# A change to a kernel

A Trainium2 kernel in raw Bass. Each change is traced through the code before it is run; then its result is given, and at the end why.

## The inputs

From the reference program:

~~~python
kernel_name = 'mk_prb_d2_jaxref_r8_4bf721'
~~~

The reference program's inputs, by name, type and shape:

~~~text
L0_attn_x: float32 [2, 1024, 512]
L0_attn_Wqkv: float32 [512, 384]
L0_attn_bqkv: float32 [384]
L0_attn_Wo: float32 [128, 512]
L0_attn_bo: float32 [512]
L0_ffn_W_res: float32 [16, 512]
L0_ffn_W_pre: float32 [4, 512]
L0_ffn_W_post: float32 [4, 512]
L0_ffn_H_res_base: float32 [4, 4]
L0_ffn_H_pre_base: float32 [4]
L0_ffn_H_post_base: float32 [4]
L0_ffn_gate: float32 [1]
L0_ffn_W_branch: float32 [128, 128]
L1_attn_Wq: float32 [4096, 512]
L1_attn_Wk_down: float32 [256, 512]
L1_attn_Wv_down: float32 [256, 512]
L1_attn_Wk_up: float32 [1024, 256]
L1_attn_Wv_up: float32 [1024, 256]
L1_attn_Wo: float32 [512, 4096]
L1_ffn_weight: float32 [512, 512]
L1_ffn_lora_A: float32 [8, 512, 16]
L1_ffn_lora_B: float32 [8, 16, 512]
L1_ffn_gw1: float32 [32, 512]
L1_ffn_gb1: float32 [32]
L1_ffn_ln_gamma: float32 [32]
L1_ffn_ln_beta: float32 [32]
L1_ffn_gw2: float32 [8, 32]
L1_ffn_gb2: float32 [8]
~~~

## The kernel

This version passes the check below. Parts that the changes do not touch are left out, as marked.

~~~python
from contextlib import ExitStack
import numpy as np
import concourse.bass as bass
from concourse import mybir
F32 = mybir.dt.float32
F32R = mybir.dt.float32r
BF16 = mybir.dt.bfloat16
ALU = mybir.AluOpType
ACT = mybir.ActivationFunctionType
AX = mybir.AxisListType
P = 128
B, S, HID = 2, 1024, 512
N = B * S
NT = N // P
TB = S // P
CH = HID // P
D = 128
LN_EPS = 1e-5
RMS_EPS = 1.1920929e-07
NS = 4
# ... lines 21 to 27 left out
HEADS, KV_HEADS = 32, 8
REP = HEADS // KV_HEADS
LAT = D // 4
LATW = KV_HEADS * LAT
LC = LATW // P
KVW = KV_HEADS * D
EXP, TOPK, RANK = 8, 2, 16
# ... lines 35 to 40 left out
KV_SLOTS, UPS = 4, 32
class Shared:
    def __init__(self, nc):
        self.nc, self.own, self.cleared = nc, [], []
    def semaphore(self, name):
        self.own.append(self.nc.alloc_semaphore(name))
        return self.own[-1]
# ... lines 48 to 54 left out
XT, WQ, WO, REST, SCALING, KEPT = 34, 66, 82, 98, 202, 204
def placed(nc, name, kb, shape, dt=F32):
    return nc.alloc_sbuf_tensor_at(name, shape, dt, offset=BASE + int(kb * 1024))
class Column:
    def __init__(self, nc, kb, end):
        self.nc, self.at, self.end = nc, kb, end
    def __call__(self, name, shape, dt=F32):
        kb = self.at
        bytes_ = (2 if dt == BF16 else 4) * int(np.prod(shape[1:]))
        self.at += -(-bytes_ // 32) * 32 / 1024
        assert self.at <= self.end, (name, self.at, self.end)
        return placed(self.nc, name, kb, shape, dt)
# ... lines 67 to 73 left out
def f32(ap):
    return ap.bitcast(F32)
# ... lines 76 to 87 left out
def layer0_project(nc, a, m, bank):
    with ExitStack() as ctx:
        def sem(name):
            return m.semaphore(name)
# ... lines 92 to 98 left out
        sb = Column(nc, 196, SCALING)
        small = sb("small0", [P, SMALL0])
        bqkv, zbase, bo = small[:, 0:3], small[:, 3:3 + NLOG], small[:, 3 + NLOG:SMALL0]
        st = sb("st0", [P, NT, 6])
        mv = sb("mv0", [P, NT, 2])
        rstd = sb("rstd0", [P, NT])
        rms = sb("rms0", [P, NT])
        tmpv = sb("tmpv0", [P, 2, NT])
        mhalf = sb("mhalf0", [P, NT])
        bq = sb("bq0", [P, 1])
        vT = sb("vT0", [P, 512])
        xn, x1 = m.xn0, m.acc
        Z, K, T = m.sk_z, m.sk_k, m.mix
        x_in = [sem(f"a_x_in{n}") for n in range(4)]
        w_in, const, bq_ok = sem("a_w_in"), sem("a_const"), sem("a_bq")
        st_done, mv_done, var_eps, rstd_ok, xn_ok = sem("a_st"), sem("a_mv"), sem("a_var"), sem("a_rstd"), sem("a_xn")
# ... lines 115 to 122 left out
        TQ = 4
# ... lines 124 to 145 left out
        def _(pool):
# ... lines 147 to 153 left out
            def rstd_of(n):
                cols = slice(TQ * n, TQ * n + TQ)
# ... lines 156 to 159 left out
            def rms_of(half):
                cols = slice(TB * half, TB * half + TB)
# ... lines 162 to 196 left out
        def _(dve):
# ... lines 198 to 203 left out
            def stat(t):
                dve.bn_stats(st[:, t, :], x1[:, t, :]).then_inc(st_done, 1)
            def aggregate(n):
                for t in range(TQ * n, TQ * n + TQ):
                    dve.wait_ge(st_done, t + 1)
                    dve.bn_aggr(mv[:, t, :], st[:, t, :]).then_inc(mv_done, 1)
            def stats(n):
                dve.wait_ge(x_in[n], 16)
                for t in range(TQ * n, TQ * n + TQ):
                    stat(t)
                aggregate(n)
# ... lines 215 to 222 left out
            def low_xT(t):
                dve.wait_ge(xT_hi, t + 1)
                cols = slice(t * P, t * P + P)
# ... lines 226 to 344 left out
        def _(pe):
# ... lines 346 to 354 left out
            def product(bk, wh, wl, out, n):
                cols = slice(512 * n, 512 * n + 512)
# ... lines 357 to 420 left out
def layer0_mix(nc, a, m, bank, bank2):
    with ExitStack() as ctx:
        def sem(name):
            return m.semaphore(name)
        sb = Column(nc, 196, SCALING)
        UQ = 4
# ... lines 427 to 434 left out
        PT_SLOTS = 3
# ... lines 436 to 440 left out
        xn, x1 = m.xn0, m.acc
# ... lines 442 to 445 left out
        xp_ok, xp_mm, xpT_ok, y_mm, y_ok = (sem("b_" + n) for n in ("xp", "xpmm", "xpT", "ymm", "y"))
        s_mm, smax, p_exp, p_inv = (sem("b_" + n) for n in ("smm", "smax", "pexp", "pinv"))
# ... lines 448 to 453 stand in the diff
        BY_ACT, SHARE_SLOTS = range(TB - 3, TB), 8
        slots = placed(nc, "slots", XT, [P, SHARE_SLOTS, NS, D])
        def out_bank(t):
            return bank[(7, 6, 0, 1)[t % UQ] if t >= NT - UQ else 7 - t % 2][:]
        block = ctx.enter_context(nc.Block())
        @block.sync
        def _(sp):
# ... lines 461 to 465 left out
            for (_, low), src in zip(m.right[0], (m.gw1_s, m.la_s, m.lb_s, m.wf_s, m.dn_s)):
                sp.dma_start(f32(low[:]), src).then_inc(m.ffn_in, 16)
            sp.dma_start(m.xn_s, xn[:, TB:NT, :]).then_inc(later, 16)
            sp.wait_ge(y_ok, 4)
            sp.dma_start(m.y_s, y[:, TB:NT, :]).then_inc(m.y_stored, 16)
# ... lines 471 to 476 stand in the diff
                    for k in range(PARTS):
# ... lines 478 to 483 stand in the diff
            def after(ins):
                nonlocal done
# ... lines 486 to 514 left out
            def maximum(t):
                dve.wait_ge(s_mm, t + 1)
# ... lines 517 to 527 left out
            for t in range(UQ, NT):
                at = FIRST_MAX + PER_UNIT * (t // UQ - 1) + (2, 6, 10, 15)[t % UQ]
# ... lines 530 to 550 left out
            for k in range(PARTS):
                dve.wait_ge(factor_ok[k], 1 + HALVES)
# ... lines 553 to 559 left out
            mixes, at = 0, HALVES
            ready = {t: (x1_ok, t + 1) for t in range(TB)}
            for tiles in ((0, 1), (2, 3, 4)):
                for j in range(NS + 1):
                    for t in tiles:
# ... lines 565 to 567 left out
                        for i in range(NS):
                            into = x1[:, t, i * D:i * D + D]
                            dve.scalar_tensor_tensor(out=into, in0=xn[:, t, j * D:(j + 1) * D] if j < NS else y[:, t, :],
                                                     scalar=T[:, t, i, j:j + 1] if j < NS else rw[:, t, 1, i:i + 1], in1=into,
                                                     op0=ALU.mult, op1=ALU.add).then_inc(mixed, 1)
                        mixes += NS
                        ready[t] = mixed, mixes
                        for step, unit_tile in between.pop(at, ()):
                            step(unit_tile)
                        at += 1
# ... lines 578 to 587 stand in the diff
            act.activation(lcol[:], col[:], ACT.Ln).then_inc(logs_ok, 1)
            act.wait_ge(z_ok, 1)
            act.activation(K[:], Z[:], ACT.Exp).then_inc(k_ok, 1)
# ... lines 591 to 594 left out
            def share(t):
                if t == 0:
                    act.wait_ge(chain, RW_DONE)
                if t >= UQ:
                    act.wait_ge(xp_mm, t // UQ)
# ... lines 600 to 602 left out
            def turn_xp(n):
                act.wait_ge(xp_mm, n + 1)
                act.activation(y[:, UQ * n:UQ * n + UQ, :].rearrange("p t d -> p (t d)"), bank[0 if n < UNITS - 1 else 5][:], ACT.Copy).then_inc(xpT_ok, 1)
            def take_y(n):
                act.wait_ge(y_mm, n + 1)
                act.activation(y[:, UQ * n:UQ * n + UQ, :].rearrange("p t d -> p (t d)"), bank[1 if n < UNITS - 1 else 5][:], ACT.Copy).then_inc(y_ok, 1)
# ... lines 609 to 618 left out
            def weight_high(high, low):
                act.activation(high, f32(low), ACT.Copy).then_inc(m.ffn_hi, 1)
            for unit in range(UNITS + 1):
                for qt in range(UQ):
                    if unit:
                        if qt == 0 and unit < UNITS:
                            take_y(unit - 1)
                        for j in TURNS[qt]:
                            n = TB * (unit - 1) + j
                            act.wait_ge(t_mm, n + 1)
                            if n >= PT_SLOTS:
                                act.wait_ge(pv_mm, n - PT_SLOTS + 1)
# ... lines 631 to 633 left out
                        if qt == UQ - 1:
                            act.wait_ge(pv_mm, TB * unit)
# ... lines 636 to 661 left out
        def _(pe):
# ... lines 663 to 675 left out
            def scores(t):
# ... lines 677 to 681 left out
                last.then_inc(s_mm, 1)
# ... lines 683 to 687 left out
            for unit in range(UNITS + 1):
                bp = (unit - 1) * UQ // TB
                for qt in range(UQ):
# ... lines 691 to 693 left out
                    if unit:
                        def turn(j):
# ... lines 696 to 701 left out
                        if qt == 0:
# ... lines 703 to 706 left out
                            pe.wait_ge(p_exp, UQ * unit)
# ... lines 708 to 710 left out
                        for j in WEIGHS[qt]:
                            n = TB * (unit - 1) + j
                            pe.wait_ge(t_ok, n + 1)
                            if j == 0 and unit > 1:
                                pe.wait_ge(x1_ok, UQ * (unit - 1))
                            pe.matmul(bank[6][:], m.v0[:, bp * TB + j, :], pT[:, n % PT_SLOTS, :], start=j == 0,
                                      stop=j == TB - 1).then_inc(pv_mm, 1)
# ... lines 718 to 742 left out
def layer1_inputs(nc, a, m, bank, b):
    with ExitStack() as ctx:
        def sem(name):
            return m.semaphore(f"c{b}_{name}")
        def at(name, kb, shape, dt=F32):
            return placed(nc, f"{name}{b}", kb, shape, dt)
        first, final = b == 0, b == B - 1
        TQ, HALVES = 4, 2
        x1 = m.acc[:, TB * b:TB * b + TB, :]
# ... lines 752 to 758 stand in the diff
        tmpT = at("tmpT", 190, [P, S])
        tmpT_first = at("tmpT_first", 178, [P, S])
        dn_parts = tuple(x[:].rearrange("p c (g k e) -> p c g k e", g=KV_HEADS, k=2) for x in (dn_h, dn_l))
        col = Column(nc, 194, KEPT)
        sb = lambda name, shape, dt=F32: col(f"{name}{b}", shape, dt)
        small = sb("small1", [P, SMALL1])
        tw_h = [at(f"tw_h{i}_", 182 + 2 * i, [P, 512], F32R) for i in range(2)]
        tw = [x[:, 512 * k:512 * k + 512] for x in (tmpT_first, tmpT) for k in range(2)]
        if final:
            wexp = sb("wexp", [P, TQ, EXP, RANK])
# ... lines 769 to 776 stand in the diff
        gates, score, rev = sb("gates", [P, TB, EXP]), sb("score", [P, TB, EXP]), sb("rev", [P, TB, EXP])
        top, best, tg = sb("top", [P, TOPK, TB]), sb("best", [P, TB]), sb("tg", [P, TOPK, TB])
        hT_at = col.at
        hT = sb("hT", [GH, 512])
        tw_l = [at("tw_l_even", hT_at, [P, 512], F32R), at("tw_l_odd", h_at, [P, 512], F32R)]
        pick = m.pick[:, b]
        if first:
            bo, bo_in, bo_ok = sb("bo1", [P, HID]), sem("bo_in"), sem("bo_ok")
# ... lines 785 to 791 stand in the diff
        chain, hvar, hrstd, diff, ediff, cnt_mm = (sem(n) for n in ("chain", "hvar", "hrstd", "diff", "ediff", "cnt"))
        dn_mm, dn_hi, dn_ok = sem("dnmm"), sem("dnhi"), sem("dnok")
        kv_mm, kv_hi, kv_lo = sem("kvmm"), sem("kvhi"), sem("kvlo")
# ... lines 795 to 805 left out
        MAINS = 6
        SUMS = [("main", t) for t in range(MAINS)]
# ... lines 808 to 811 left out
        TOTAL = len(SUMS)
# ... lines 813 to 815 left out
        def _(sp):
            sp.dma_start(small[:], a["small1"]).then_inc(w_in, 16)
            if first:
                sp.dma_start(bo[:], a["small0"][:, 3 + NLOG:SMALL0]).then_inc(bo_in, 16)
                for kv in range(2):
                    sp.dma_start(f32(up_l[:, kv, :, :]), m.up_s[:, kv, :, :]).then_inc(p_in[kv], 16)
                sp.wait_ge(w_lo, 8)
                for k, (high, low) in enumerate(RIGHT):
                    sp.dma_start(m.parts[k][:, 0], f32(high[:])).then_inc(parts_out, 16)
                    sp.dma_start(m.parts[k][:, 1], f32(low[:])).then_inc(parts_out, 16)
                sp.wait_ge(w_lo, 16)
# ... lines 827 to 833 stand in the diff
                    sp.dma_start(f32(up[:]), m.up_parts[:, k]).then_inc(p_in[5], 16)
            if first:
                sp.wait_ge(lr_ok, HALVES)
                sp.dma_start(m.tmp_s, tmpT[:]).then_inc(spilled, 16)
            sp.wait_ge(dn_mm, len(downs))
            if first:
                sp.wait_ge(parts_out, 16 * 12)
            sp.dma_start(f32(m.wq[b][:, 1]), m.wq_s[0]).then_inc(m.wq_in[b], 16)
            if not first:
                sp.dma_start(tmpT_first[:], m.tmp_s).then_inc(tmp_in, 16)
            for w, (kind, i, n) in enumerate(ups):
                sp.wait_ge(kv_lo, w + 1)
                if kind == "k":
                    sp.dma_start(m.k_s[b * KV_HEADS + n, :, :, i * 512:i * 512 + 512], f32(st_kv[:, w % SLOTS])).then_inc(stored[w % SLOTS], 16)
# ... lines 848 to 876 stand in the diff
                for kv in range(2):
                    pool.wait_ge(p_in[kv], 16)
                    for c in range(LC):
                        for k in range(2):
                            ks = slice(512 * k, 512 * k + 512)
                            pool.tensor_tensor(up_h[:, kv, c, ks], f32(up_l[:, kv, c, ks]), m.zero[:].to_broadcast([P, 512]), ALU.add).then_inc(w_hi, 1)
                            pool.wait_ge(w_hi, 4 * kv + 2 * c + k + 1)
                            pool.tensor_tensor(up_l[:, kv, c, ks], f32(up_l[:, kv, c, ks]), f32(up_h[:, kv, c, ks]), ALU.subtract).then_inc(w_lo, 1)
                pool.wait_ge(bo_in, 16)
# ... lines 886 to 892 stand in the diff
        def latent_parts(d, bk):
            pr, n = downs[d]
            for half in range(2):
                for odd in range(2):
                    rows = slice(odd * 64, odd * 64 + 64)
                    cols = slice((2 * pr + half) * P + n * 64, (2 * pr + half) * P + n * 64 + 64)
                    src = bk[half * 64:half * 64 + 64, :].rearrange("p (t r q) -> p r q t", r=4, q=2)[:, :, odd, :]
# ... lines 900 to 914 stand in the diff
                dve.wait_ge(xT_hi, t + 1)
                cols = slice(t * P, t * P + P)
                dve.tensor_tensor(xT_l[:, :, cols], bank[t % 2][:].rearrange("p (c t) -> p c t", c=CH),
                                  f32(xT_h[:, :, cols]), ALU.subtract).then_inc(xT_lo, 1)
            def add_sum(p):
                kind, t = SUMS[p]
                x = m.acc[:, t, :] if kind == "lora" else x1[:, t, :]
                dve.wait_ge(main_mm, p + 1)
                dve.wait_ge(xn_ok, t + 1 if kind != "lora" else TB)
# ... lines 924 to 947 left out
            def gating():
                dve.wait_ge(h_ok, HALVES)
# ... lines 950 to 956 left out
                dve.tensor_scalar(hstat[:, 1, :], hstat[:, 1, :], 1.0 / GH, LN_EPS, ALU.mult, ALU.add).then_inc(hvar, 1)
# ... lines 958 to 960 left out
                dve.wait_ge(hrstd, 1)
# ... lines 962 to 994 left out
                yield
                after(dve.tensor_tensor(tg[:, 1, :], tg[:, 1, :], tg[:, 0, :], ALU.mult))
# ... lines 997 to 1004 stand in the diff
            def allow():
                dve.wait_ge(cnt_mm, 1)
                after(dve.tensor_scalar(m.allowed[:].rearrange("p k e -> p (k e)"), bank[MAIN_BANKS[0]][:, 0:TOPK * EXP], float(CAPACITY), ALPHA,
# ... lines 1008 to 1012 left out
            def weigh_low_rank(n):
# ... lines 1014 to 1016 left out
                if n == 2:
                    dve.wait_ge(lr_ok, HALVES)
                dve.tensor_tensor(tw[n], tw[n], bank[SHARE_BANK][:], ALU.mult).then_inc(tw_ok, 1)
            def low_rank_low(n):
                if n >= 2:
                    dve.wait_ge(main_mm, place_of["lora", TQ * (n - 2) + TQ - 1] + 1)
# ... lines 1023 to 1055 left out
            added = MAINS
# ... lines 1057 to 1079 left out
        def _(act):
# ... lines 1081 to 1096 left out
            def spread(n):
# ... lines 1098 to 1101 left out
                act.activation(wexp[:], src.unsqueeze(3).to_broadcast([P, TQ, EXP, RANK]), ACT.Copy).then_inc(wx_ok, 1)
            def low_rank_high(n):
                act.wait_ge(tw_ok, n + 1)
                if n >= 2:
                    act.wait_ge(main_mm, place_of["lora", TQ * (n - 2) + TQ - 1] + 1)
# ... lines 1107 to 1119 left out
            for w in range(len(ups)):
                slot = w % SLOTS
                act.wait_ge(kv_mm, w + 1)
# ... lines 1123 to 1135 left out
        def _(pe):
            def turn_x(t):
                pe.wait_ge(xn_ok, t + 1)
# ... lines 1139 to 1143 left out
            def sums(p):
                kind, t = SUMS[p]
                ts = slice(t * P, t * P + P)
                if p >= 2:
                    pe.wait_ge(main_ok, p - 1)
# ... lines 1149 to 1155 stand in the diff
                        pe.matmul(out, xT_h[:, c, ts], wf_l[:, c, :], start=False, stop=False)
                    pe.wait_ge(xT_lo, t + 1)
                    for c in range(CH):
                        last = pe.matmul(out, xT_l[:, c, ts], wf_h[:, c, :], start=False, stop=c == CH - 1 and kind == "main")
                if kind != "main":
                    tile = t if kind == "lora" else TB + t
                    n, cols = tile // TQ, slice(tile % TQ * P, tile % TQ * P + P)
                    pe.wait_ge(tw_lo, n + 1)
                    if tile == 0:
                        pe.wait_ge(p_in[2], 32)
                    last = mm3(pe, bank[MAIN_BANKS[p % 2]][:], [(tw_h[n % 2][:, cols], tw_l[n % 2][:, cols], lb_h[:], lb_l[:])], start=kind == "lora")
                last.then_inc(main_mm, 1)
            def count():
                pe.wait_ge(diff, 2)
                pe.matmul(bank[MAIN_BANKS[0]][:, 0:TOPK * EXP], m.ones[:], m.counts[:, 0], start=True, stop=True).then_inc(cnt_mm, 1)
# ... lines 1171 to 1177 left out
            def products(n):
                cols = slice(512 * n, 512 * n + 512)
# ... lines 1180 to 1183 left out
                elif first:
                    pe.wait_ge(w_lo, 6)
                else:
                    pe.wait_ge(p_in[0], 32)
                    pe.wait_ge(p_in[1], 32)
# ... lines 1189 to 1203 left out
            def down(d):
                pr, n = downs[d]
                if d == 0:
                    pe.wait_ge(w_lo, 7) if first else pe.wait_ge(p_in[4], 32)
# ... lines 1208 to 1215 left out
                mm3(pe, bank[DOWN_BANKS[d % 3]][:], [(w(dn_parts[0], c), w(dn_parts[1], c), x(xT_h, c), x(xT_l, c))
                                                     for c in range(CH)]).then_inc(dn_mm, 1)
            def up(w):
                kind, i, n = ups[w]
                if w == 0:
                    pe.wait_ge(dn_ok, len(downs))
                    pe.wait_ge(lr_ok, HALVES)
                    pe.wait_ge(h_ok, HALVES)
                    if not first:
                        pe.wait_ge(p_in[5], 32)
# ... lines 1226 to 1273 left out
def layer1_attention(nc, a, m, bank, bank2, out, b):
    with ExitStack() as ctx:
        def sem(name):
            return m.semaphore(f"{name}{b}")
        HALF = S // 2
        ITERS = KV_HEADS
        named = Column(nc, REST, KEPT)
        def sb(name, shape, dt=F32):
            return named(f"{name}{b}", shape, dt)
# ... lines 1283 to 1289 left out
        PT_SLOTS = 3
# ... lines 1291 to 1297 left out
        s_mm, s_max, p_exp, p_inv, p_ok, p_last = (sem("e_" + n) for n in ("s_mm", "s_max", "p_exp", "p_inv", "p_ok", "p_last"))
        t_mm, t_hi, t_lo, pv_mm = (sem("e_" + n) for n in ("t_mm", "t_hi", "t_lo", "pv_mm"))
        o_hi, o_lo, w_mm, x_add = (sem("e_" + n) for n in ("o_hi", "o_lo", "w_mm", "x_add"))
        stored, causal_ok, s_seen = sem("e_stored"), sem("e_causal"), sem("e_s_seen")
        mixes_later = b < B - 1
        if mixes_later:
            later_x, later_y, product = sb("later_x", [P, HID]), sb("later_y", [P, D]), sb("product", [P, NS, D])
            later_in, mixed = sem("e_later_in"), sem("e_mixed")
# ... lines 1306 to 1308 left out
            pauses = [("qparts", 0), ("qparts", 1), ("norm", 0, 3), ("qparts", 3), ("turn", 0, 3), ("turn", 1, 2), ("turn", 2, 2),
                      ("turn", 3, 2), ("turn", 3, 4), ("heads", 3), ("turn", 4, 0), ("turn", 4, 2), ("heads", 4), ("turn", 5, 0),
                      ("turn", 5, 2), ("heads", 5), ("turn", 6, 0), ("max", 7, 2), ("heads", 7), ("add", 7)]
            half_at = [(it, p) for it in range(mixing_from + 1)
                       for p in (pauses[5:] if it == recentred else pauses[:5] if it == mixing_from else pauses)]
            half_at = {where: half for half, where in enumerate(half_at)}
            assert len(half_at) == halves and half_at[recentred, pauses[5]] == 2 * LATER_CHUNK
# ... lines 1316 to 1321 stand in the diff
                            7: {0: (1, 1, 1), 2: (1, 1, 2), 3: (1, 1, 2), 4: (1, 1, 2)}}
            def factors(half):
                return half + (half >= 2 * LATER_CHUNK)
        QS = 2 * REP
        SC = TB * REP
        TILES = TB * (TB + 1) // 2
        T0, PV0, O0, X0 = 2, PT_SLOTS, 1, 1
# ... lines 1329 to 1333 left out
        def q_bank(k, first=False):
# ... lines 1335 to 1345 left out
        def steps(last):
# ... lines 1347 to 1388 left out
            for u in range(1, TB):
# ... lines 1390 to 1394 left out
                first, second = len(rest) // 3, len(rest) * 2 // 3
# ... lines 1396 to 1446 left out
        def _(sp):
# ... lines 1448 to 1453 left out
            def later_loads(t):
                if t:
                    sp.wait_ge(mixed, 2 * (NS + 1) * t)
                sp.dma_start(later_x[:], m.xn_s[:, t, :]).then_inc(later_in, 16)
                sp.dma_start(later_y[:], m.y_s[:, t, :]).then_inc(later_in, 16)
            def loads(it, g, mixed_now=()):
# ... lines 1460 to 1463 left out
                sp.wait_ge(pv_mm, it * TILES + (PV0 + first_tile(4)))
# ... lines 1465 to 1468 left out
                sp.wait_ge(s_mm, it * SC + SC)
                for k in (1, 0):
                    load(keys[:, k, :], keys_of(g, k)).then_inc(k_in, 16)
                sp.wait_ge(pv_mm, it * TILES + (PV0 + TILES))
# ... lines 1473 to 1478 left out
            for i in range(KV_SLOTS):
                sp.wait_ge(m.stored[b][i], 16 * (UPS // KV_SLOTS))
# ... lines 1481 to 1485 left out
            if b == B - 1:
                sp.dma_start(out[0].rearrange("(t p) c -> p t c", p=P), m.acc[:, 0:TB, :]).then_inc(stored, 16)
            if mixes_later:
                sp.wait_ge(m.y_stored, 16)
                later_loads(0)
            for it in range(ITERS - 1):
                loads(it, it + 1, tiles_of.get(it, ()) if mixes_later else ())
# ... lines 1493 to 1498 stand in the diff
                if b == B - 1:
                    sp.dma_start(out[b, i * P:i * P + P, :], m.acc[:, TB * b + i, :]).then_inc(stored, 16)
            if b == B - 1:
                sp.wait_ge(stored, 16 * (1 + TB))
        @block.gpsimd
        def _(pool):
            for i in range(KV_SLOTS):
                pool.wait_ge(m.stored[b][i], 16 * (UPS // KV_SLOTS))
# ... lines 1507 to 1511 left out
            pool.memset(free[:, 1:2], 0.0).then_inc(pv_mm, PV0)
            pool.memset(free[:, 2:3], 0.0).then_inc(o_lo, O0)
            pool.memset(free[:, 3:4], 0.0).then_inc(x_add, X0)
            def mixing(t):
                x = m.acc[:, TB * (b + 1) + t, :].rearrange("p (i c) -> p i c", i=NS)
                pool.wait_ge(later_in, 32 * (t + 1))
                for j in range(NS + 1):
# ... lines 1519 to 1521 left out
                    if n:
                        pool.wait_ge(mixed, n)
                    pool.tensor_tensor(product[:], stream.unsqueeze(1).to_broadcast([P, NS, D]),
                                       weight.unsqueeze(2).to_broadcast([P, NS, D]), ALU.mult).then_inc(mixed, 1)
                    pool.wait_ge(mixed, n + 1)
                    pool.tensor_tensor(x, x, product[:], ALU.add).then_inc(mixed, 1)
                    yield
            def body(it, last, beside=iter(())):
                for kind, *arg in steps(last):
# ... lines 1531 to 1536 left out
                    if kind == "norm" and arg[1] < REP - 1:
                        u, h = arg
                        p = probs[u % 2][:, h, 0:(TB - u) * P]
                        pool.wait_ge(p_inv, it * SC + (REP * u + h + 1))
# ... lines 1541 to 1560 left out
                    yield from mixing(t)
            if mixes_later:
                for it in range(ITERS):
# ... lines 1564 to 1569 stand in the diff
                body(ITERS - 1, True)
        @block.vector
        def _(dve):
            def query_low(k, n, first=False):
                h, cols = q_place(k)
# ... lines 1575 to 1589 left out
            def finish():
# ... lines 1591 to 1593 left out
                dve.wait_ge(share, 1)
                dve.tensor_tensor(T1, T1, over_cols(m.col1), ALU.mult).then_inc(share, 1)
                dve.wait_ge(share, 2)
# ... lines 1597 to 1602 stand in the diff
                    if mixes_later and (it, (kind, *arg)) in half_at:
# ... lines 1604 to 1609 stand in the diff
                        h = arg[1]
                        off, n, _ = columns(u)
                        dve.wait_ge(s_mm, it * SC + (REP * u + h + 1))
# ... lines 1613 to 1616 left out
                    elif kind == "norm":
                        h = arg[1]
                        dve.wait_ge(p_exp, it * SC + (REP * u + h + 1))
                        dve.reciprocal(rinv[:, u, h:h + 1], rsum[:, u, h:h + 1]).then_inc(p_inv, 1)
                        if h == REP - 1:
                            p = probs[u % 2][:, h, 0:(TB - u) * P]
                            dve.wait_ge(p_inv, it * SC + (REP * u + h + 1))
                            dve.tensor_scalar(p, p, rinv[:, u, h:h + 1], None, ALU.mult).then_inc(p_last, 1)
                    elif kind == "turn":
                        n = first_tile(u) + arg[1]
                        dve.wait_ge(t_hi, it * TILES + (n + 1))
# ... lines 1628 to 1649 left out
        def _(act):
            def query_high(k, n, first=False):
                h, cols = q_place(k)
                act.wait_ge(q_mm, n)
                act.activation(q[:, 0, h, cols], q_bank(k, first), ACT.Copy, scale=SCALE).then_inc(q_hi, 1)
            def body(it, last):
                for kind, *arg in steps(last):
                    u = arg[0]
                    if kind == "probs":
                        h = arg[1]
                        off, n, _ = columns(u)
                        act.wait_ge(s_max, it * SC + (REP * u + h + 1))
# ... lines 1662 to 1666 left out
                    elif kind == "turn":
                        n = first_tile(u) + arg[1]
                        act.wait_ge(pv_mm, it * TILES + (n + 1))
                        act.wait_ge(t_mm, it * TILES + (n + 1))
                        act.activation(pT[:, n % PT_SLOTS, 0, :], bank[T_BANK + n % 2], ACT.Copy).then_inc(t_hi, 1)
                    elif kind == "heads":
                        act.wait_ge(pv_mm, it * TILES + (PV0 + first_tile(u + 1)))
# ... lines 1674 to 1690 left out
        def _(pe):
            def queries(k, chunks, first=False):
                h, cols = q_place(k)
# ... lines 1694 to 1696 left out
            def body(it, last):
                for kind, *arg in steps(last):
                    u = arg[0]
                    if kind == "scores":
# ... lines 1701 to 1716 left out
                        ins.then_inc(s_mm, 1)
                    elif kind == "turn":
# ... lines 1719 to 1725 left out
                        pe.wait_ge(t_lo, it * TILES + (T0 + n - 1))
# ... lines 1727 to 1729 left out
                    elif kind == "weigh":
# ... lines 1731 to 1738 left out
                        pe.wait_ge(t_hi, it * TILES + (n + 1))
                        pe.matmul(bank[O_BANK], vals[:, 0, j, :], pT[:, n % PT_SLOTS, 0, :], start=k == 0, stop=False)
                        pe.matmul(bank[O_BANK], vals[:, 1, j, :], pT[:, n % PT_SLOTS, 0, :], start=False, stop=False)
                        pe.wait_ge(t_lo, it * TILES + (T0 + n + 1))
                        pe.matmul(bank[O_BANK], vals[:, 0, j, :], pT[:, n % PT_SLOTS, 1, :], start=False, stop=j == 0).then_inc(pv_mm, 1)
# ... lines 1744 to 1757 left out
                    elif kind == "query":
# ... lines 1759 to 1762 left out
                        elif u >= REP:
                            if u == REP:
                                pe.wait_ge(wq_ok, it * CH + 2 * CH)
                            pe.wait_ge(x_add, it * TB + (X0 + int(u) - 1))
                        if u < QS - 1:
                            queries(u, range(CH)).then_inc(q_mm, 1)
                        elif u == QS - 1:
                            queries(u, range(CH // 2))
                        else:
                            queries(int(u), range(CH // 2, CH)).then_inc(q_mm, 1)
            pe.wait_ge(wq_ok, CH)
            for k in range(REP):
                queries(REP + k, range(CH), True).then_inc(q_mm, 1)
# ... lines 1776 to 1778 left out
def program(nc, a, out):
    with ExitStack() as ctx:
# ... lines 1781 to 1784 left out
        m.acc = placed(nc, "acc", 0, [P, NT, HID])
        consts = Column(nc, 32, XT)
        m.ident, m.ones, m.zero = consts("ident", [P, P]), consts("ones", [P, P]), consts("zero", [P, 1])
        m.z1 = consts("later_z", [P, TB, NS, NS])
        m.sm1, m.row1, m.col1 = (consts(n, [P, TB, NS]) for n in ("later_sum", "later_row", "later_col"))
# ... lines 1790 to 1801 stand in the diff
        m.gw1_s, m.la_s, m.lb_s = internal("gw1_copy", (P, CH, P)), internal("la_copy", (P, CH, P)), internal("lb_copy", (P, HID))
        m.wf_s, m.dn_s = internal("wf_copy", (P, CH, HID)), internal("dn_copy", (P, CH, HID))
        m.up_s = internal("up_copy", (P, 2, LC, KVW))
        m.COPIES = 6 + 2 * KV_HEADS
        m.parts = [internal("gw1_parts", (P, 2, CH, P)), internal("la_parts", (P, 2, CH, P)), internal("lb_parts", (P, 2, HID)),
                   internal("wf_parts", (P, 2, CH, HID)), internal("dn_parts", (P, 2, CH, HID))]
        m.up_parts = internal("up_parts", (P, 2, 2, LC, KVW))
        m.k_s = internal("k_parts", (B * KV_HEADS, P, 2, S))
        m.v_s = internal("v_parts", (B, P, 2, TB, KV_HEADS, D))
# ... lines 1811 to 1816 stand in the diff
        m.xn0 = placed(nc, "xn0", 98, [P, NT, HID])
        m.q0, m.k0, m.v0 = placed(nc, "q0", 130, [P, N]), placed(nc, "k0", 138, [P, N]), placed(nc, "v0", 146, [P, NT, D])
        m.logits = placed(nc, "logits", 194, [P, NT, NLOG])
        m.xT, m.wq, m.wo, m.right = [], [], [], []
        for b in range(B):
# ... lines 1822 to 1828 stand in the diff
        layer0_project(nc, a, m, bank)
        m.end_stage()
        layer0_mix(nc, a, m, bank, bank2)
        m.end_stage()
        for b in range(B):
# ... lines 1834 to 1885 left out
~~~

## The check

Each version is built for the chip and then run in the instruction-level simulator with its race detector on. The run must end, and the outputs must be finite and agree with the reference within bounds. A version can fail by a data race, a semaphore race, a deadlock, NaN or inf, wrong values, a read of memory that it has not written, or a refusal by the build. The simulator fills memory that was never written with NaN and refuses most reads of bytes that still belong to an earlier tile.

## Change 1, to the kernel above

~~~diff
--- before.py
+++ after.py
@@ -448,6 +448,8 @@
         t_mm, t_ok, pv_mm = (sem("b_" + n) for n in ("tmm", "t", "pv"))
         o_ok, wo_mm, x1_ok, mixed = (sem("b_" + n) for n in ("o", "womm", "x1", "mixed"))
         part_ok, part_mm, added = sem("b_part"), sem("b_partmm"), sem("b_added")
+        st_done, mv_done, var_eps, half_ok = sem("b_st"), sem("b_mv"), sem("b_var"), sem("b_half")
+        stat, mv, veps, rstd, mhalf = m.stat[0], m.mv[0], m.veps[0], m.rstd[0], m.mhalf[0]
         RW_MAX, RW_DONE, GATE, LATER_HEAD = 2, 6, 9, 14
         TURNS, WEIGHS = ((0, 1, 2), (3, 4), (5, 6), (7,)), ((0,), (1, 2), (3, 4), (5, 6, 7))
         FIRST_MAX, PER_UNIT, HALVES = 7, 20, 2 * SINKHORN_ITERS - EARLY_HALVES
@@ -471,6 +473,7 @@
             sp.wait_ge(later, 16)
         @block.gpsimd
         def _(pool):
+            pool.memset(mhalf, -0.5).then_inc(half_ok, 1)
             pool.wait_ge(k_ok, 1)
             with pool.Fori(0, HALVES // 2) as it:
                 for half in range(2):
@@ -478,6 +481,13 @@
                         factor = wide_rows(part_of(row, k)) if half else wide_cols(part_of(col, k))
                         pool.wait_ge(factor_ok[k], it * 2 + (1 + half))
                         pool.tensor_tensor(part_of(T, k), part_of(K, k), factor, ALU.mult).then_inc(scaled[k], 1)
+            pool.wait_ge(half_ok, 1)
+            for n in range(TB // UQ):
+                cols = slice(UQ * n, UQ * n + UQ)
+                pool.wait_ge(mv_done, UQ * (n + 1))
+                pool.tensor_scalar(veps[:, cols], mv[:, cols, 1], 1.0, LN_EPS, ALU.mult, ALU.add).then_inc(var_eps, 1)
+                pool.wait_ge(var_eps, n + 1)
+                pool.tensor_tensor(rstd[:, cols], veps[:, cols], mhalf[:, cols], ALU.pow).then_inc(m.rstd_ok[0], 1)
         @block.vector
         def _(dve):
             done = 0
@@ -578,10 +588,26 @@
             assert not between, (at, between)
             for t in range(NT - UQ, NT):
                 add_heads(t)
+            def stats(*tiles):
+                for t in tiles:
+                    dve.bn_stats(stat[:, t, :], x1[:, t, :]).then_inc(st_done, 1)
+            def aggregate(*tiles):
+                for t in tiles:
+                    dve.wait_ge(st_done, t + 1)
+                    dve.bn_aggr(mv[:, t, :], stat[:, t, :]).then_inc(mv_done, 1)
             for n, t in enumerate(BY_ACT):
+                if t == TB - 1:
+                    dve.wait_ge(mixed, mixes)
+                    stats(*range(BY_ACT[0]))
+                    aggregate(*range(UQ))
                 dve.wait_ge(part_mm, (NS + 1) * (n + 1))
                 dve.wait_ge(x1_ok, t + 1)
                 dve.tensor_tensor(x1[:, t, :], x1[:, t, :], bank[2 + n][:], ALU.add).then_inc(added, 1)
+            dve.wait_ge(added, len(BY_ACT) - 1)
+            stats(*BY_ACT[:-1])
+            dve.wait_ge(added, len(BY_ACT))
+            stats(BY_ACT[-1])
+            aggregate(*range(UQ, TB))
         @block.scalar
         def _(act):
             act.activation(lrow[:], row[:], ACT.Ln).then_inc(logs_ok, 1)
@@ -752,7 +778,7 @@
         xT_h, xT_l = m.xT[b][:, 0], m.xT[b][:, 1]
         RIGHT = m.right[b]
         (gw1_h, gw1_l), (la_h, la_l), (lb_h, lb_l), (wf_h, wf_l), (dn_h, dn_l) = RIGHT
-        up_h, up_l = at("up_h", 98, [P, 2, LC, KVW], F32R), at("up_l", 114, [P, 2, LC, KVW], F32R)
+        up_h, up_l = at("up_h", 98 if first else WO, [P, 2, LC, KVW], F32R), at("up_l", 114, [P, 2, LC, KVW], F32R)
         cmp_h, cmp_l = at("cmp_h", 130, [P, 2 * LC, S], F32R), at("cmp_l", 146, [P, 2 * LC, S], F32R)
         SLOTS = KV_SLOTS
         xn, st_kv = at("xn1", 162, [P, TB, HID]), at("kv_out", 162, [P, SLOTS, 2, 512], F32R)
@@ -769,8 +795,7 @@
         gamma, beta = small[:, 0:GH], small[:, GH:2 * GH]
         gw2 = small[:, 2 * GH:2 * GH + EXP * GH].rearrange("p (e g) -> p e g", e=EXP)
         gb2, gb1 = small[:, SMALL1 - EXP - 1:SMALL1 - 1], small[0:GH, SMALL1 - 1:SMALL1]
-        stat, mv = sb("st1", [P, TB, 6]), sb("mv1", [P, TB, 2])
-        veps, rstd, mhalf = sb("veps1", [P, TB]), sb("rstd1", [P, TB]), sb("mhalf1", [P, TB])
+        mv, rstd, mhalf, rstd_ok = m.mv[b], m.rstd[b], m.mhalf[b], m.rstd_ok[b]
         h_at = col.at
         h, hs = sb("h", [P, TB, GH]), sb("hs", [P, TB, GH])
         hstat = sb("hstat", [P, 3, TB])
@@ -785,7 +810,7 @@
         w_in, const, w_lo, w_hi = sem("w_in"), sem("const"), sem("w_lo"), sem("w_hi")
         p_in = [sem(f"p_in{i}") for i in range(6)]
         parts_out = sem("parts_out")
-        st_done, mv_done, var_eps, rstd_ok, xn_ok = sem("st"), sem("mv"), sem("var"), sem("rstd"), sem("xn")
+        xn_ok = sem("xn")
         xT_mm, xT_hi, xT_lo = sem("xTmm"), sem("xThi"), sem("xTlo")
         h_mm, hT_ok, ht_mm, h_ok, lr_mm, lr_ok = (sem(n) for n in ("hmm", "hT", "htmm", "h", "lrmm", "lr"))
         main_mm, main_ok = sem("main"), sem("mainok")
@@ -827,7 +852,7 @@
                 for k, up in enumerate((up_h, up_l)):
                     sp.dma_start(m.up_parts[:, k], f32(up[:])).then_inc(parts_out, 16)
             else:
-                for k in (3, 0, 1, 4, 2):
+                for k in (0, 1, 4, 2):
                     for j, part in enumerate(RIGHT[k]):
                         sp.dma_start(f32(part[:]), m.parts[k][:, j]).then_inc(p_in[k], 16)
                 for k, up in enumerate((up_h, up_l)):
@@ -848,29 +873,25 @@
                 else:
                     dst = m.v_s[b, :, :, i, 4 * n:4 * n + 4, :].rearrange("p k g d -> p k (g d)")
                     sp.dma_start(dst, f32(st_kv[:, w % SLOTS])).then_inc(stored[w % SLOTS], 16)
-            sp.wait_ge(main_mm, TOTAL)
+            if first:
+                sp.wait_ge(main_mm, TOTAL)
+            else:
+                sp.wait_ge(kv_mm, UPS)
             sp.dma_start(f32(m.wo[b][:, 1]), m.wo_s[0]).then_inc(m.wo_in[b], 16)
             if first:
                 sp.wait_ge(parts_out, 16 * 12)
                 sp.wait_ge(spilled, 16)
         @block.gpsimd
         def _(pool):
-            pool.memset(mhalf[:], -0.5).then_inc(const, 1)
             for e in range(EXP):
                 pool.memset(rev[:, :, e:e + 1], float(EXP - e)).then_inc(const, 1)
-            pool.wait_ge(const, 1 + EXP)
+            pool.wait_ge(const, EXP)
             def split_low(high, low):
                 pool.tensor_tensor(low, f32(low), f32(high), ALU.subtract).then_inc(w_lo, 1)
-            for n in range(HALVES):
-                if first:
-                    pool.wait_ge(m.ffn_hi, TB)
-                    for c in (2 * n, 2 * n + 1):
-                        split_low(wf_h[:, c], wf_l[:, c])
-                cols = slice(TQ * n, TQ * n + TQ)
-                pool.wait_ge(mv_done, TQ * (n + 1))
-                pool.tensor_scalar(veps[:, cols], mv[:, cols, 1], 1.0, LN_EPS, ALU.mult, ALU.add).then_inc(var_eps, 1)
-                pool.wait_ge(var_eps, n + 1)
-                pool.tensor_tensor(rstd[:, cols], veps[:, cols], mhalf[:, cols], ALU.pow).then_inc(rstd_ok, 1)
+            if first:
+                pool.wait_ge(m.ffn_hi, TB)
+                for c in range(CH):
+                    split_low(wf_h[:, c], wf_l[:, c])
             if first:
                 for high, low in ((gw1_h, gw1_l), (la_h, la_l), (dn_h, dn_l), (lb_h, lb_l)):
                     split_low(high[:], low[:])
@@ -886,7 +907,7 @@
                 for t in range(TB, NT):
                     pool.tensor_tensor(m.acc[:, t, :], m.acc[:, t, :], bo[:], ALU.add).then_inc(bo_ok, 1)
             pool.wait_ge(hvar, 1)
-            pool.tensor_tensor(hstat[:, 2, :], hstat[:, 1, :], mhalf[:], ALU.pow).then_inc(hrstd, 1)
+            pool.tensor_tensor(hstat[:, 2, :], hstat[:, 1, :], mhalf, ALU.pow).then_inc(hrstd, 1)
             pool.wait_ge(m.wq_in[b], 16)
             for c in range(CH):
                 split_weights(pool, m, m.w_hi[b], m.wq[b], c, c + 1, m.wq_ok[b])
@@ -900,15 +921,8 @@
                     yield cmp_h[rows, :, cols], cmp_l[rows, :, cols], src
         @block.vector
         def _(dve):
-            def stats(n):
-                for t in range(TQ * n, TQ * n + TQ):
-                    dve.bn_stats(stat[:, t, :], x1[:, t, :]).then_inc(st_done, 1)
-                for t in range(TQ * n, TQ * n + TQ):
-                    dve.wait_ge(st_done, t + 1)
-                    dve.bn_aggr(mv[:, t, :], stat[:, t, :]).then_inc(mv_done, 1)
             def norm(t):
                 dve.wait_ge(rstd_ok, t // TQ + 1)
-                dve.wait_ge(mv_done, t // TQ * TQ + TQ)
                 dve.tensor_scalar(xn[:, t, :], x1[:, t, :], mv[:, t, 0:1], rstd[:, t:t + 1], ALU.subtract,
                                   ALU.mult).then_inc(xn_ok, 1)
             def low_xT(t):
@@ -997,8 +1011,6 @@
                 for k in range(TOPK):
                     after(dve.tensor_tensor(pick[:, :, k, :], pick[:, :, k, :], bc(tg[:, k, :]), ALU.mult))
                     yield
-            stats(0)
-            stats(1)
             def weigh_picks(k):
                 weigh = m.allowed[:, k, :].unsqueeze(1).unsqueeze(1).to_broadcast([P, B, TB, EXP])
                 after(dve.tensor_tensor(m.pick[:, :, :, k, :], m.pick[:, :, :, k, :], weigh, ALU.mult))
@@ -1149,7 +1161,7 @@
                 if kind != "lora":
                     pe.wait_ge(xT_hi, t + 1)
                     if p == 0:
-                        pe.wait_ge(w_lo, 4) if first else pe.wait_ge(p_in[3], 32)
+                        pe.wait_ge(w_lo, 4) if first else pe.wait_ge(m.wide_in, 32)
                     out = bank[MAIN_BANKS[p % 2]][:]
                     for c in range(CH):
                         pe.matmul(out, xT_h[:, c, ts], wf_h[:, c, :], start=c == 0, stop=False)
@@ -1316,6 +1328,8 @@
             over_rows = lambda x: x[:].unsqueeze(3).to_broadcast([P, TB, NS, NS])
             over_cols = lambda x: x[:].unsqueeze(2).to_broadcast([P, TB, NS, NS])
             T1 = m.mix[:, TB * (b + 1):TB * (b + 2)]
+            st_done, mv_done, var_eps, half_ok = sem("e_st"), sem("e_mv"), sem("e_var"), sem("e_half")
+            stats_at = {("turn", 5, 0): (0, 1), ("turn", 5, 2): (2, 3), ("heads", 5): (4, 5), ("turn", 6, 1): (6, 7)}
             tiles_of = {5: (0, 1), 6: (2, 3, 4), 7: (5, 6, 7)}
             spread = {0: (1, 1, 1), 2: (1, 1, 1), 4: (0, 0, 2), 5: (1, 1, 2), 7: (0, 0, 3)}
             mixing_steps = {5: {2: (1, 1, 1), 4: (0, 0, 2), 5: (1, 1, 1), 7: (0, 0, 2)}, 6: spread,
@@ -1493,6 +1507,11 @@
             if mixes_later:
                 for t in tiles_of[ITERS - 1][:-1]:
                     later_loads(t + 1)
+                wide_h, wide_l = m.right[b + 1][3]
+                sp.wait_ge(s_mm, ITERS * SC)
+                sp.dma_start(f32(wide_h[:]), m.parts[3][:, 0]).then_inc(m.wide_in, 16)
+                sp.wait_ge(pv_mm, PV0 + ITERS * TILES)
+                sp.dma_start(f32(wide_l[:]), m.parts[3][:, 1]).then_inc(m.wide_in, 16)
             for u in range(TB):
                 i = TB - 1 - u
                 sp.wait_ge(x_add, X0 + TB * (ITERS - 1) + u + 1)
@@ -1564,6 +1583,12 @@
                     if it == 0:
                         scaling(0)
                     body(it, it == ITERS - 1, mixings(it) if it >= mixing_from else iter(()))
+                pool.memset(m.mhalf[b + 1], -0.5).then_inc(half_ok, 1)
+                pool.wait_ge(half_ok, 1)
+                pool.wait_ge(mv_done, TB)
+                pool.tensor_scalar(m.veps[b + 1], m.mv[b + 1][:, :, 1], 1.0, LN_EPS, ALU.mult, ALU.add).then_inc(var_eps, 1)
+                pool.wait_ge(var_eps, 1)
+                pool.tensor_tensor(m.rstd[b + 1], m.veps[b + 1], m.mhalf[b + 1], ALU.pow).then_inc(m.rstd_ok[b + 1], 2)
             else:
                 with pool.Fori(0, ITERS - 1) as it:
                     body(it, False)
@@ -1597,6 +1622,13 @@
                 dve.tensor_scalar(mix, mix, m.gate[:, 2:3], None, ALU.mult).then_inc(share, 1)
                 dve.wait_ge(share, 3)
                 dve.tensor_scalar(mix[:, :, 0:NZ:NS + 1], mix[:, :, 0:NZ:NS + 1], m.gate[:, 3:4], None, ALU.add).then_inc(share_ok, 1)
+            def next_stats(tiles):
+                for t in tiles:
+                    dve.wait_ge(mixed, 2 * (NS + 1) * (t + 1))
+                    dve.bn_stats(m.stat[b + 1][:, t, :], m.acc[:, TB * (b + 1) + t, :]).then_inc(st_done, 1)
+                for t in tiles:
+                    dve.wait_ge(st_done, t + 1)
+                    dve.bn_aggr(m.mv[b + 1][:, t, :], m.stat[b + 1][:, t, :]).then_inc(mv_done, 1)
             def body(it, last):
                 for kind, *arg in steps(last):
                     u = arg[0]
@@ -1604,6 +1636,8 @@
                         factor(half_at[it, (kind, *arg)])
                     if mixes_later and (it, kind, *arg) == (recentred, "norm", 0, 3):
                         recentre()
+                    if mixes_later and it == ITERS - 1 and (kind, *arg) in stats_at:
+                        next_stats(stats_at[(kind, *arg)])
                     if mixes_later and (it, kind, *arg) == (mixing_from, "turn", 1, 2):
                         finish()
                     if kind == "max":
@@ -1790,12 +1824,16 @@
         scaling = Column(nc, SCALING, KEPT)
         m.sk_z, m.sk_k = (scaling(n, [P, TB, NS, NS]) for n in ("sk_z", "sk_k"))
         m.sk_sum, m.sk_row, m.sk_col, m.sk_lrow, m.sk_lcol = (scaling(n, [P, TB, NS]) for n in ("sk_s", "sk_row", "sk_col", "sk_lr", "sk_lc"))
-        kept = Column(nc, KEPT, 207.8)
+        kept = Column(nc, KEPT, 207.875)
         m.pick, m.counts = kept("pick", [P, B, TB, TOPK, EXP]), kept("counts", [P, B, TOPK * EXP])
         m.allowed = kept("allowed", [P, TOPK, EXP])
         m.mix, m.rw = kept("mix", [P, NT, NS, NS]), kept("rw", [P, NT, 2, NS])
         m.k1, m.gate = kept("later_k", [P, TB, NS, NS]), kept("gate", [P, 4])
         m.lrow1, m.lcol1 = kept("later_lrow", [P, TB, NS]), kept("later_lcol", [P, TB, NS])
+        norms = kept("norms0", [P, TB * 11]), placed(nc, "norms1", 33.03125, [P, TB * 11])
+        m.stat, m.mv, m.veps, m.rstd, m.mhalf = ([f(x) for x in norms] for f in (
+            lambda x: x[:, 0:TB * 6].rearrange("p (t k) -> p t k", k=6), lambda x: x[:, TB * 6:TB * 8].rearrange("p (t k) -> p t k", k=2),
+            lambda x: x[:, TB * 8:TB * 9], lambda x: x[:, TB * 9:TB * 10], lambda x: x[:, TB * 10:TB * 11]))
         def internal(name, shape):
             return nc.dram_tensor(name, shape, F32, kind="Internal").ap()
         m.wq_s, m.wo_s = internal("wq_copy", (KV_HEADS, P, CH, REP * D)), internal("wo_copy", (KV_HEADS, P, REP, HID))
@@ -1811,6 +1849,7 @@
         m.tmp_s = internal("tmp_parts", (P, S))
         m.xn_s, m.y_s = internal("xn_later", (P, TB, HID)), internal("y_later", (P, TB, D))
         m.ffn_in, m.ffn_hi, m.copied, m.y_stored = (ctx.enter_context(nc.semaphore(n)) for n in ("ffn_in", "ffn_hi", "copied", "y_stored"))
+        m.rstd_ok, m.wide_in = [ctx.enter_context(nc.semaphore(f"rstd_ok{b}")) for b in range(B)], ctx.enter_context(nc.semaphore("wide_in"))
         m.w_hi, m.wq_in, m.wq_ok, m.wo_in = ([ctx.enter_context(nc.semaphore(f"{n}{b}")) for b in range(B)]
                                              for n in ("w_hi", "wq_in", "wq_ok", "wo_in"))
         m.stored = [[ctx.enter_context(nc.semaphore(f"stored{b}_{i}")) for i in range(KV_SLOTS)] for b in range(B)]
@@ -1822,7 +1861,7 @@
             m.xT.append(placed(nc, f"xT{b}", XT, [P, 2, CH, S], F32R))
             m.wq.append(placed(nc, f"wq{b}", WQ, [P, 2, CH, REP * D], F32R))
             m.wo.append(placed(nc, f"wo{b}", WO, [P, 2, REP, HID], F32R))
-            places = ((178, "gw1", [P, CH, P]), (182, "la", [P, CH, P]), (186, "lb", [P, HID]), (WO, "wf", [P, CH, HID]),
+            places = ((178, "gw1", [P, CH, P]), (182, "la", [P, CH, P]), (186, "lb", [P, HID]), (98 if b else WO, "wf", [P, CH, HID]),
                       (WQ, "dn", [P, CH, HID]))
             m.right.append([tuple(placed(nc, f"{name}_{part}{b}", kb + k * shape[-1] * (shape[1] if len(shape) > 2 else 1) / 256, shape, F32R)
                                   for k, part in enumerate("hl")) for kb, name, shape in places])
~~~

### Trace

**Step 1. Hunks in order.**
- `layer0_mix`: four semaphores and views of norms slot 0; Pool sets `mhalf` at the start and computes `veps` and `rstd` at the end; DVE gains `stats` and `aggregate` on `x1` tiles 0–7.
- `layer1_inputs`: `up_h` moves to WO for b=1; local norm tiles and four semaphores go; `p_in[3]` loads go; the `wo` load waits `kv_mm` for b=1; `const` count drops by one; Pool splits `wf` in one run; the DVE `stats` calls and one `mv_done` wait go; PE waits `m.wide_in`.
- `layer1_attention` (b=0): SP loads `wf` parts of batch 1; Pool computes `rstd` of batch 1; DVE computes statistics at four steps.
- `program`: `kept` limit 207.875, `norms0`, `norms1` at 33.03125, `rstd_ok`, `wide_in`, and `wf` of b=1 at 98.

**Step 2. Space in `kept`, in bytes.**
pick 1024, counts 128, allowed 64, mix 1024, rw 512, k1 512, gate 32 (padded), lrow1 128, lcol1 128 sum to 3552. `norms0` is 8·11·4 = 352, giving 3904 = 3.8125 KiB, so the end is 207.8125, under the assert's 207.875. `BASE` is left out; the Trainium skill gives about 208 KiB per partition after the descriptor scratch, so a small `BASE` fits. The views cover 48 + 16 + 8 + 8 + 8 = 88 floats, exactly `TB * 11`.

**Step 3. What lies under `norms1`?**
`consts` starts at 32: ident 512 B, ones 512 B, zero 32 B, so `later_z` starts at 33.03125 and holds 512 B. `norms1` covers its first 352 B, up to 33.375; `later_sum` starts at 33.53125 and is untouched. Is `m.z1` still needed when slot 1 is written? The first write is `dve.bn_stats(m.stat[b + 1]...)` at `it == ITERS - 1`, iteration 7. `recentre()` runs at `recentred` and `finish()` at `mixing_from`; `mixing_steps` begins at 5. `finish` as printed works on `T1` and `col1`, not `z1`. Each statistic first waits `mixed`, which Pool raises only with the finished mix. The body of `recentre` is left out; on the printed lines, the scaling is over before the bytes are reused. Pool's `memset(m.mhalf[b + 1], -0.5)` comes after every `body` call.

**Step 4. Statistics in `layer0_mix`.**
`BY_ACT` is 5, 6, 7. The mix loop adds 5 tiles · 5 streams · 4 = 100 to `mixed`; at t=7 `dve.wait_ge(mixed, mixes)` waits 100, so tiles 0–4 are final. `stats(0..4)` brings `st_done` to 5; `aggregate(0..3)` waits 1..4 and brings `mv_done` to 4. The third add makes `added` 3. `dve.wait_ge(added, 2)` covers tiles 5 and 6, then the wait of 3 covers tile 7. `st_done` reaches 8 in tile order, so the waits 5..8 of the last `aggregate` name the right tiles. `mv_done` ends at 8.

Do Pool's waits agree? n=0 waits 4, n=1 waits 8; `var_eps` waits 1, 2; `half_ok` is waited before `pow`. `rstd_ok[0]` ends at 2. The DVE sequence needs nothing from that Pool tail, so no cycle appears. The Vector page warns that the DRAIN does not make same-engine read-after-write safe; here every such pair has a semaphore wait.

**Step 5. Slot 0 in `layer1_inputs`.**
`norm(t)` waits `rstd_ok` at `t // 4 + 1`, at most 2. `rstd_ok` comes from `ctx.enter_context`, not from `m.semaphore`, so the stage's own list does not hold it. The removed `mv_done` wait is implied: Pool raised `rstd_ok` after waiting `mv_done`. Batch 0 of `m.acc` gets no later printed write before `norm`; the `bo` additions touch tiles `TB` to `NT`. `mhalf` is now an access pattern, and `hstat` power takes it without `[:]`; its bytes were set in the earlier stage.

**Step 6. Counts on `const` and `w_lo`.**
`const` now gets 8 from the `rev` memsets, and Pool waits `EXP` = 8. Does any consumer still want 9? None is printed; the gating code waits `hrstd`, which Pool raises after that wait, so `rev` is ordered. `w_lo` still counts 4 for `wf`, 8 after the other four, 16 after `up`; the waits 4, 6, 7, 8, 16 hold the same meanings.

**Step 7. The swap of `wf` and `up_h` for b=1.**
`up_h` is 2·2·1024·4 = 16 KiB, at 82–98, exactly WO. `wf` is two 8 KiB parts at 98–106 and 106–114; `up_l` starts at 114. SP loads `up_h` in `layer1_inputs`, after the attention stage that read `m.wo[0]`. `m.wo[1][:, 1]` lands on 90–98, the second half of `up_h`. The new gate is `sp.wait_ge(kv_mm, UPS)`, 32 products, after which PE has read all of `up_h`; SP has also waited `kv_lo` for every w. `wf` no longer lies there, so dropping `main_mm` for b=1 loses nothing.

**Step 8. `wf` loaded during attention of b=0.**
`REST` is 98, so 98–114 belongs to the attention column, whose allocations are left out. The gates indicate what is expected there: `s_mm >= ITERS * SC` = 256 is the last score product, and `pv_mm >= PV0 + ITERS * TILES` = 3 + 288 the last weighing. `keys` [P, 2, 1024] and `vals` [P, 2, 8, 128] are 8 KiB each, matching the two parts, and in each iteration the existing reload of `keys` and the last reload of `vals` use the same final counts. Their order in the column cannot be confirmed. The two DMAs share `wide_in`, yet PE waits the full 32, so a partial count cannot pass. The source `m.parts[3]` was written under `parts_out`, waited at 16·12 in the b=0 stage.

**Step 9. Can the DVE statistics of iteration 7 deadlock?**
Row u has `TB - u` tiles: u=5 has 0..2, u=6 has 0 and 1. So ("turn",5,0), ("turn",5,2) and ("turn",6,1) exist; ("heads",5) appears in `pauses`. All four together give `mv_done` 8 and Pool waits 8. The waits are `mixed` 20, 40, 60, 80 at the highest tile of each pair. Pool's iteration 7 spreads 3 + 4 + 4 + 4 = 15 steps over u up to 4, which is three tiles times five, so its mixing belongs to rows before 5. DVE blocks only at later steps, having done the DVE work those rows need. SP's `later_loads(6)` and `(7)` need `mixed` 60 and 70 only, and stand before the new loads. Exact Pool positions are in left-out lines.

**Step 10. `rstd_ok[1]`.**
One `then_inc(..., 2)` meets both waits 1 and 2; the code raises `pv_mm` by 3 on a Pool memset likewise. All eight columns are written before it. `stats_at` and `st_done` sit in the `mixes_later` block and are used only under that guard.

**Step 11. Weighing.**
No fault was found. The riskiest new access is the write of `wf` over 98–114 while attention still runs, closed by `sp.wait_ge(s_mm, ITERS * SC)` and `sp.wait_ge(pv_mm, PV0 + ITERS * TILES)` if the column starts with `keys` and `vals`. Second is `norms1` over `later_z`, closed by the `mixed` waits. A data race would be the likeliest failure; the forecast is a pass.

Verdict before the run: it passes the check (chance of passing: 82 in 100).

### Result

The version passed the check.

## Why change 1 passed

A near version failed with a data race:

~~~text
RaceCondition: Single-core race (core 0)
WRITE(bo10_2936) without proper synchronization with prior op READ(norms0_73) which is DVE instruction #675, but this WRITE is only synchronized with DVE instructions through #674. The current op is SDMA packets on HWDGE queue of SP (qSPDynamicHW) engines 0,1,2,3,4,5,6,7,8,9,10,11,12,13,14,15 (#38 on engine 0).
[cut]
~~~

From that version to this one:

~~~diff
--- before.py
+++ after.py
@@ -1825,5 +1825,5 @@
         m.sk_z, m.sk_k = (scaling(n, [P, TB, NS, NS]) for n in ("sk_z", "sk_k"))
         m.sk_sum, m.sk_row, m.sk_col, m.sk_lrow, m.sk_lcol = (scaling(n, [P, TB, NS]) for n in ("sk_s", "sk_row", "sk_col", "sk_lr", "sk_lc"))
-        kept = Column(nc, KEPT, 207.8)
+        kept = Column(nc, KEPT, 207.875)
         m.pick, m.counts = kept("pick", [P, B, TB, TOPK, EXP]), kept("counts", [P, B, TOPK * EXP])
         m.allowed = kept("allowed", [P, TOPK, EXP])
@@ -1831,5 +1831,5 @@
         m.k1, m.gate = kept("later_k", [P, TB, NS, NS]), kept("gate", [P, 4])
         m.lrow1, m.lcol1 = kept("later_lrow", [P, TB, NS]), kept("later_lcol", [P, TB, NS])
-        norms = placed(nc, "norms0", 201.5, [P, TB * 11]), placed(nc, "norms1", 33.03125, [P, TB * 11])
+        norms = kept("norms0", [P, TB * 11]), placed(nc, "norms1", 33.03125, [P, TB * 11])
         m.stat, m.mv, m.veps, m.rstd, m.mhalf = ([f(x) for x in norms] for f in (
             lambda x: x[:, 0:TB * 6].rearrange("p (t k) -> p t k", k=6), lambda x: x[:, TB * 6:TB * 8].rearrange("p (t k) -> p t k", k=2),
~~~

The change makes batch 0's norm statistics outlive a stage: `layer0_mix` writes them and `norm(t)` in `layer1_inputs` reads `mv` and `rstd`. Their bytes must therefore lie outside the scratch that these two stages use while the statistics are live, unless a wait orders the two uses. `kept("norms0", [P, TB * 11])` does this: `kept` starts at KEPT = 204, and the stage columns printed end at SCALING or KEPT under `assert self.at <= self.end`.

The near version put `norms0` at 201.5, inside layer 1's column `Column(nc, 194, KEPT)`. The message shows `bo10`, which is `bo1` of b = 0, sharing bytes with it. SP loads it with `sp.dma_start(bo[:], ...)` early in the stage, with no printed wait in between.

DVE instruction #675 still reads `norms0`, and SP is ordered only through #674. The message does not name the kind of instruction; likely #675 is the first `norm`, just past the stage boundary.

The other differing line makes the move buildable: the column sums to 3552 + 352 = 3904 bytes, ending at 207.8125, above the old limit of 207.8 and below 207.875.

The deciding rule comes from the message: a write over bytes that another engine still reads must be ordered after that read. The code meets it by disjoint placement.

The trace in hindsight. Step 2 is nearest to the cause: it sums `kept` to 3904 bytes and sets `norms0` there, but it treats the place only as a space question and never asks which stage scratch could overlap statistics kept across a stage. Step 11 names the `wf` load and `norms1` as the riskiest accesses, not `norms0`. Steps 3, 8 and 9 rested on left-out lines: the body of `recentre`, the order of the attention column, and Pool's exact positions. Step 2 also left `BASE` open. The pass settles these doubts for the simulator and the build; no chip run is shown.

To carry over. When a change moves a stage's local buffer so that it lives across two stages, compare its byte range with every scratch column of both stages, including DMA loads issued at the start of the second one, besides checking the space total.
